# A change to a kernel

A Trainium2 kernel in raw Bass. Each change is traced through the code before it is run; then its result is given, and at the end why.

## The inputs

From the reference program:

~~~python
kernel_name = 'mk_adaln_d1_jaxref_r8_d39bb7'
~~~

The reference program's inputs, by name, type and shape:

~~~text
L0_attn_x: float32 [4, 1024, 128]
L0_attn_w_qkv: float32 [384, 128]
L0_attn_w_proj: float32 [128, 128]
L0_attn_b_proj: float32 [128]
L0_ffn_g1: float32 [128]
L0_ffn_g2: float32 [128]
L0_ffn_wq: float32 [128, 1024]
L0_ffn_wk: float32 [128, 256]
L0_ffn_wv: float32 [128, 256]
L0_ffn_wo: float32 [1024, 128]
L0_ffn_router_w: float32 [128, 8]
L0_ffn_router_b: float32 [8]
L0_ffn_w1: float32 [8, 128, 256]
L0_ffn_w2: float32 [8, 128, 256]
L0_ffn_w3: float32 [8, 256, 128]
L0_c: float32 [4, 128]
L0_wmod: float32 [128, 768]
~~~

## The kernel

This version passes the check below. Parts that the changes do not touch are left out, as marked.

~~~python
from contextlib import ExitStack
import numpy as np
import concourse.bass as bass
from concourse import mybir
F32 = mybir.dt.float32
F16 = mybir.dt.float16
BF16 = mybir.dt.bfloat16
I32 = mybir.dt.int32
U32 = mybir.dt.uint32
ALU = mybir.AluOpType
ACT = mybir.ActivationFunctionType
AX = mybir.AxisListType
P = 128
B, S, D = 4, 1024, 128
NT = S // P
HKV, G, HD = 4, 4, 64
# ... lines 17 to 33 left out
BLOCKS = [(j, i) for bank in OBANK for j in range(NT) for i in bank if i >= j]
SPH = len(BLOCKS) // 4
SPR = G * SPH
VW = 2 * HD + 2
def segments(c):
    out = []
    for at, (j, i) in enumerate(BLOCKS[4 * c:4 * c + 4]):
# ... lines 41 to 45 left out
PIECES = [(i, h) for i in range(NT - 1, -1, -1) for h in range(i // 4 + 1)]
# ... lines 47 to 51 left out
PROJ = {6: ("k", 0), 7: ("k", 1), 8: ("q", 0, 0), 9: ("r", 0, 0), 10: ("q", 0, 1), 11: ("r", 0, 1), 12: ("v",),
# ... lines 53 to 57 left out
def side_work(first, last):
    steps = []
    for s in range(SPR):
        h, c = divmod(s, SPH)
        now = []
        maxima = not (last and h == G - 1)
        if c < 6 and maxima:
            now += [("max", h, *PIECES[2 * c + n]) for n in range(2)]
        if not last and s in PROJ:
            now.append(PROJ[s])
        if not first and s in OUTP:
            now.append(OUTP[s])
        if c == 6 and maxima:
            now.append(("row", h))
        steps.append(now)
    return steps
PROLOGUE = [PROJ[s] for s in sorted(PROJ)] + [("max", G - 1, *p) for p in PIECES] + [("row", G - 1)]
EPILOGUE = [OUTP[s] for s in sorted(OUTP)]
# ... lines 76 to 81 stand in the diff
    return it * len(mine) + sum(1 for k in mine if k < s)
def flat(steps):
    return [e for st in steps for e in st]
def start(it, eng=None):
    if isinstance(it, int) and it == 0:
        return count(PROLOGUE, eng)
    if isinstance(it, int) and it == NKV:
        return start(NKV - 1, eng) + count(flat(side_work(False, True)), eng)
    return it * count(flat(side_work(False, False)), eng) + (count(PROLOGUE, eng) - count(EPILOGUE, eng))
SB = 3
assert all(count(w) % SB == 0 for w in (PROLOGUE, flat(side_work(True, False)), flat(side_work(False, False))))
class Steps:
    def __init__(self, widths):
        self.width = widths
        self.chunks = []
        self.first = []
        for s, w in enumerate(widths):
# ... lines 99 to 104 left out
    def emptied(self, c, bank):
        return (c + 1 - bank) // 2
def build(nc, x, cT, wmod, w_qkvT, w_projT, b_proj, g1, g2, w_kv, w_o, router_w, router_b, w_exp, consts,
          cos_t, sin_t, out):
    ctx = ExitStack()
    with ctx:
        def sb(name, shape, dt=F32):
            return ctx.enter_context(nc.sbuf_tensor(name, shape, dt))
        def sem(name):
            return ctx.enter_context(nc.semaphore(name))
        rows_in = nc.dram_tensor("rows_in", [ETILES * P, DW], F32).ap()
        xnT_d = nc.dram_tensor("xnT_d", [B, P, S], F32).ap()
        rows_out = nc.dram_tensor("rows_out", [NTOK + ETILES * P, D], F32).ap()
        psS = ctx.enter_context(nc.psum_tensor("psS", [P, 2, 1024], F32))
        psT = ctx.enter_context(nc.psum_tensor("psT", [P, 2, 512], F32))
        psO = ctx.enter_context(nc.psum_tensor("psO", [P, 2, 512], F32))
        score_banks = [psS[:, 0, 0:512], psS[:, 0, 512:1024]]
        out_banks = [psS[:, 1, 0:512], psS[:, 1, 512:1024], psO[:, 0, :]]
        side_banks = [psT[:, 0, :], psT[:, 1, :], psO[:, 1, :]]
        psTf = psT[:, :, :].rearrange("p a b -> p (a b)")
        cst = sb("cst", [P, 3 * P + 48 + 2 * ETILES + NTT])
        ident, maskf = cst[:, 0:P], cst[:, P:2 * P]
# ... lines 127 to 138 left out
        earlier = sb("earlier", [P, P], BF16)
# ... lines 140 to 169 left out
        xn = carve(S)
# ... lines 171 to 174 left out
        n1, sq1, n2, sq2 = (tiles(carve(S)) for _ in range(4))
# ... lines 176 to 247 left out
        n1_V, n1_P, n1_t, n1_T = sem("norm1_vec"), sem("norm1_pool"), sem("norm1_turned"), sem("norm1_T")
        n2_V, n2_P, n2_t, n2_T = sem("norm2_vec"), sem("norm2_pool"), sem("norm2_turned"), sem("norm2_T")
# ... lines 250 to 252 left out
        xn_out = sem("xn_out")
# ... lines 254 to 256 left out
        r_sum, r_hi, r_lo, qk_in = sem("rotated"), sem("high_halves"), sem("low_halves"), sem("qk_in")
# ... lines 258 to 260 left out
        b_scores, b_exp, b_out, b_sum, b_norm, ones_set = (sem("b_scores"), sem("b_exp"), sem("b_out"), sem("b_sum"),
                                                           sem("b_norm"), sem("ones_set"))
# ... lines 263 to 281 left out
        N1V, N1P, N2V, N2P = 6, 4, 9, 9
# ... lines 283 to 292 left out
        def m_xs(k):
            return exp_xs[:, k * DW:k * DW + D]
        def psE(k):
            return psS[:, k // 2, (k % 2) * 512:(k % 2) * 512 + 512]
        @block.sync
        def _(sp):
            def load_nat(b):
                sp.dma_start(x_nat[:, :, :], x[b].rearrange("(j p) e -> p j e", p=P)).then_inc(xnat_in, 16)
            def load_row(b):
                sp.dma_start(x_row, x[b].rearrange("(p j) e -> p j e", p=P)).then_inc(xrow_in, 16)
            load_nat(0)
            n = 0
            for dst, src in ((cst[:, :], consts), (cs[:, :], cT), (wm[:, :], wmod), (wqkv[:, :], w_qkvT),
                             (wproj[:, :], w_projT), (bpb[:, :], b_proj.partition_broadcast(P)),
                             (gb1[:, :], g1.partition_broadcast(P)), (gb2[:, :], g2.partition_broadcast(P)),
                             (rbb[:, :], router_b.partition_broadcast(P)), (rw[:, :], router_w),
                             (cosb[:, :, :], cos_t), (sinb[:, :, :], sin_t)):
# ... lines 310 to 331 stand in the diff
            def load_wo(it, p):
                sp.dma_start(wo[:, p, :], w_o[it % HKV]).then_inc(wo_in[p], 16)
            def spread_qk(n, p):
                def move(dst, src):
                    sp.dma_start(dst, src).then_inc(qk_in, 16)
                sp.wait_ge(r_hi, 3 * n + 1)
                sp.wait_ge(r_lo, 3 * n + 1)
                move(kA[0:HD, p, :], kB[0:HD, p, :])
                move(kA[HD:P, p, :], kC[0:HD, p, :])
                move(kC[HD:P, p, :], kB[0:HD, p, :])
                sp.wait_ge(r_hi, 3 * n + 3)
                for h in range(2):
                    src = qhi[HD * h:HD * h + HD, :, :]
                    move(qB[0:HD, p, h::2, :], src)
                    move(qA[HD:P, p, h::2, :], src)
                sp.wait_ge(r_lo, 3 * n + 3)
                for h in range(2):
                    move(qA[0:HD, p, h::2, :], qlo[HD * h:HD * h + HD, :, :])
            def spread_row(read, p, g):
# ... lines 351 to 361 stand in the diff
                    load_round(it + 2, p)
                work = [e for e in flat(side_work(first, last)) if reader(e) == "A"]
                def row_of(h):
                    return start(it, "A") + work.index(("row", h)) + 1
                spread_row(row_of(0), p, 1)
                spread_row(row_of(1), p, 2)
                if not last:
                    spread_qk(it + 1, 1 - p)
                spread_row(row_of(2), p, 3)
                if not last:
                    spread_row(row_of(3), 1 - p, 0)
                if not first and not last:
                    sp.wait_ge(wo_used, it)
                    load_wo(it + 1, 1 - p)
            round_loads(0, 0, True, False, True)
            with sp.Fori(1, NKV - 3, 2) as it:
                round_loads(it, 1, False, False, True)
# ... lines 379 to 382 left out
            sp.wait_ge(e_slot, 1)
            sp.wait_ge(scat, 16 * NTT)
            def load_tile(k, u):
                e = sp.value_load(texp[0:1, bass.ds(u, 1)], min_val=0, max_val=E - 1)
                sp.dma_start(m_w(k), w_exp[bass.ds(e, 1)].rearrange("o p n -> (o p) n")).then_inc(slot_in[k], 16)
                sp.dma_start(exp_xs[:, k * DW:(k + 1) * DW], rows_in[bass.ds(u * P, P), :]).then_inc(slot_in[k], 16)
            for k in range(SLOTS):
                load_tile(k, k)
            with sp.Fori(0, ROUNDS - 1) as r:
                for k in range(SLOTS):
                    sp.wait_ge(m_y, r * SLOTS + k + 1)
                    load_tile(k, (r + 1) * SLOTS + k)
            for k in range(SLOTS):
                sp.wait_ge(m_out[k], 16 * ROUNDS)
            for b in range(B):
                sp.dma_start(yg[b], rows_out[b * S:(b + 1) * S, :].rearrange("(p j) d -> p j d", p=P)).then_inc(gath[b], 16)
            for b in range(B):
                if b < 2:
                    sp.wait_ge(fin_P, b + 1)
                else:
                    sp.wait_ge(fin, b - 1)
                sp.dma_start(out[b].rearrange("(p j) e -> p j e", p=P), yg[b]).then_inc(out_done, 16)
            sp.wait_ge(out_done, 16 * B)
        @block.gpsimd
        def _(pool):
# ... lines 408 to 415 left out
            def power(dst, st):
                return pool.tensor_tensor(dst[:, :], st[:, 3, :], mhalf, ALU.pow)
            def norm1(c, part):
                if part == 0:
                    pool.wait_ge(n1_V, N1V * c + 3)
                    pool.tensor_tensor(sq1, n1, n1, ALU.mult).then_inc(n1_P, 1)
                elif part == 1:
                    pool.wait_ge(n1_V, N1V * c + 5)
                    power(rstd1, st1).then_inc(n1_P, 1)
                else:
                    pool.wait_ge(n1_V, N1V * c + 6)
# ... lines 427 to 431 left out
            def norm2(c, part):
                xb, hb = x1[:, c, :, :], hres[:, c, :, :]
                if part == 0:
                    pool.wait_ge(a_proj_used, NT * (c + 1))
                    pool.sem_inc(waited, 1)
                    pool.tensor_tensor(xb, xb, bc_mod(c, 2), ALU.mult).then_inc(n2_P, 1)
                    pool.wait_ge(n2_P, N2P * c + 1)
                    pool.wait_ge(xrow_in, 16 * c + 16)
                    pool.sem_inc(waited, 1)
                    pool.tensor_tensor(xb, xb, x_row, ALU.add).then_inc(n2_P, 1)
                elif part == 1:
                    pool.wait_ge(n2_V, N2V * c + 3)
                    pool.tensor_tensor(sq2, n2, n2, ALU.mult).then_inc(n2_P, 1)
                elif part == 2:
                    pool.wait_ge(n2_V, N2V * c + 5)
                    power(rstd2, st2).then_inc(n2_P, 1)
                elif part == 3:
                    pool.wait_ge(n2_V, N2V * c + 6)
                    pool.sem_inc(waited, 1)
                    pool.tensor_tensor(n2, n2, bc_mod(c, 4), ALU.mult).then_inc(n2_P, 1)
                    pool.wait_ge(n2_P, N2P * c + 5)
                    pool.sem_inc(waited, 1)
                    pool.tensor_tensor(hb, n2, bc_mod(c, 3), ALU.add).then_inc(n2_P, 1)
                    pool.wait_ge(n2_P, N2P * c + 6)
                    pool.sem_inc(waited, 1)
                    pool.tensor_tensor(sq2, hb, hb, ALU.mult).then_inc(n2_P, 1)
                elif part == 4:
                    pool.wait_ge(n2_V, N2V * c + 8)
                    power(rstd2, st2).then_inc(n2_P, 1)
                else:
                    pool.wait_ge(n2_V, N2V * c + 9)
                    pool.tensor_tensor(n2, n2, bc_row(gb1[:, :]), ALU.mult).then_inc(n2_P, 1)
            def norms(b, first, last):
                for which, part in ((2, 0), (1, 0), (2, 1), (1, 1), (2, 2), (1, 2), (2, 3), (2, 4), (2, 5)):
                    if which == 1 and not last:
                        norm1(b + 1, part)
                    if which == 2 and not first:
                        norm2(b - 1, part)
            pool.wait_ge(mod_cp, B + 1)
            pool.wait_ge(zero_in, 16)
            for part in range(3):
                norm1(0, part)
            norms(0, True, False)
# ... lines 475 to 482 stand in the diff
                last = max(VEC_AT[e] for e in PROJ_V if (e[0] == "k" if c == 0 else e[0] in "qr" and e[1] == c - 1))
                pool.wait_ge(side_V, base + last + 1)
                pool.tensor_tensor(rp1[0:rows, t, :], rp1[0:rows, t, :], rp2[0:rows, t, :], ALU.add).then_inc(r_sum, 1)
            def low_half(c, n, p):
                t = (0, 1, 0)[c]
                pool.wait_ge(r_hi, 3 * n + c + 1)
                if c == 0:
                    pool.tensor_tensor(kC[0:HD, p, :], rp1[0:HD, t, :], kB[0:HD, p, :], ALU.subtract).then_inc(r_lo, 1)
                else:
# ... lines 492 to 502 stand in the diff
                for s in range(SPR):
                    if s not in LOW_V:
                        pool.wait_ge(b_hi, it * SPR + s + 1)
                        pool.tensor_tensor(pl[:, s % 4, :], pf[:, s % 4, :], ph[:, s % 4, :], ALU.subtract).then_inc(lo_P, 1)
                    if not last:
                        if s in SUM_AT:
                            rotated(SUM_AT[s], it + 1, start(it, "V"), 1 - p)
                        if s in LOW_AT:
                            low_half(LOW_AT[s], it + 1, 1 - p)
            pool_round(0, 0, True, False)
            with pool.Fori(1, NKV - 1, 2) as it:
                pool_round(it, 1, False, False)
                pool_round(it + 1, 0, False, False)
            pool_round(NKV - 1, 1, False, True)
            pool.wait_ge(rt_var, 1)
            for b in range(B):
                pool.tensor_tensor(rstd4[:, b, :], st4[:, b, 1, :], mhalf, ALU.pow).then_inc(rt_rstd, 1)
# ... lines 520 to 535 left out
        def _(act):
            def attend(s, a, it, scale):
# ... lines 538 to 542 left out
                for k in range(s.n + 2):
                    if k < s.n:
                        act.wait_ge(a.M, it * s.n + k + 1)
                        w = s.width[k] * P
                        act.activation(prob[:, k % 3, 0:w], psS[:, k % 2, 0:w], ACT.Exp,
                                       bias=(nmax if scale == 1.0 else nmaxs)[:, k % 4:k % 4 + 1], scale=scale,
                                       accum_out=sums[:, k:k + 1]).then_inc(a.E, 1)
                    if k >= 2:
                        for c in range(s.first[k - 2], s.first[k - 1]):
                            if c % 2 == 0:
                                turned(k - 2, c)
            act.wait_ge(const_in, 16 * NCONST)
            act.activation(ce[:, :], cs[:, :], ACT.Exp, scale=-1.0).then_inc(mod_e, 1)
            def qkv_in(b):
                act.wait_ge(n1_t, b + 1)
                act.activation(hT, psS[:, 0, :], ACT.Copy).then_inc(n1_T, 1)
                act.wait_ge(a_qkv, 3 * b + 1)
                act.activation(qT, psS[:, 1, :], ACT.Copy).then_inc(a_qkv_cp, 1)
                act.wait_ge(a_qkv, 3 * b + 2)
# ... lines 562 to 573 stand in the diff
            qkv_in(1)
            for b in range(1, B - 1):
                attend(stepsA, attA, b, A_SCALE)
                qkv_in(b + 1)
# ... lines 578 to 584 stand in the diff
                if e[0] == "turn":
                    c, h = divmod(e[1], 2)
                    ins = act.activation(aT[:, c, h * 512:(h + 1) * 512], src, ACT.Copy)
                else:
                    g = (e[1] + 1) % 2
                    ins = act.activation(hrow[:, g, :], src[0:NT, 0:P], ACT.Copy)
                ins.then_inc(side_A, 1)
            p0 = list(PROLOGUE)
            for i, e in enumerate(p0):
                if reader(e) == "A":
                    read(e, i % SB, i + 1, 0)
            def high_probs(it, s):
                act.wait_ge(b_exp, it * SPR + s + 1)
                act.activation(ph[:, s % 4, :], pf[:, s % 4, :], ACT.Copy).then_inc(b_hi, 1)
            def act_round(it, p, first, last):
                steps = side_work(first, last)
                i = 0
                for s in range(SPR):
                    act.wait_ge(b_scores, it * SPR + s + 1)
                    act.activation(pf[:, s % 4, :], score_banks[s % 2], ACT.Exp).then_inc(b_exp, 1)
                    if s > 0:
                        high_probs(it, s - 1)
                    elif not first:
                        high_probs(it - 1, SPR - 1)
                    for e in steps[s]:
# ... lines 610 to 615 stand in the diff
                act_round(it + 1, 0, False, False)
            act_round(NKV - 1, 1, False, True)
            high_probs(NKV - 1, SPR - 1)
            for i, e in enumerate(EPILOGUE):
                if reader(e) == "A":
                    read(e, i % SB, start(NKV) + i + 1, 0)
            for b in range(B):
                act.wait_ge(rt_t, b + 1)
                if b >= 2:
                    act.wait_ge(rt_mm, b - 1)
                act.activation(hfT[:, b % 2, :], psS[:, b % 2, :], ACT.Copy).then_inc(rt_T, 1)
            act.wait_ge(rt_d, 1)
            act.activation(sm2[:, :], sm1[:, :], ACT.Exp).then_inc(rt_e, 1)
            with act.Fori(0, ROUNDS) as rr:
                for k in range(SLOTS):
                    act.wait_ge(m_u, rr * SLOTS + k + 1)
                    act.activation(m_hv[:, k % 4, :], m_uv[:, k % 4, :], ACT.Gelu).then_inc(m_h, 1)
        @block.tensor
        def _(pe):
            def attend(s, a, it, scores, values):
                def turn(k):
                    pe.wait_ge(a.E, it * s.n + k + 1)
                    for c in range(s.first[k], s.first[k + 1]):
# ... lines 639 to 643 left out
                        for j in range(n):
                            last = pe.transpose(psT[:, c % 2, j * P:(j + 1) * P],
                                                prob[:, k % 3, (lo + j) * P:(lo + j + 1) * P], ident)
                        last.then_inc(a.T, 1)
# ... lines 648 to 665 left out
            for b in range(B):
                pe.wait_ge(mod_lhs, b + 1)
                if b >= 2:
                    pe.wait_ge(mod_cp, b - 1)
                for h in range(2):
                    mm = pe.matmul(psS[:, b % 2, h * 512:h * 512 + 3 * D], scB[:, b, :], wm[:, h * 3 * D:(h + 1) * 3 * D],
                                   start=True, stop=True)
                mm.then_inc(mod_mm, 1)
            def qkv_of(b):
                pe.wait_ge(n1_P, N1P * (b + 1))
                for j in range(NT):
                    last = pe.transpose(psS[:, 0, j * P:(j + 1) * P], n1[:, j, :], ident)
                last.then_inc(n1_t, 1)
                pe.wait_ge(n1_T, b + 1)
                for k, dst in ((0, psS[:, 1, :]), (1, psS[:, 0, :])):
                    for h in range(2):
                        mm = pe.matmul(dst[:, h * 512:(h + 1) * 512], wqkv[:, k * D:(k + 1) * D], hT[:, h * 512:(h + 1) * 512],
                                       start=True, stop=True)
                    mm.then_inc(a_qkv, 1)
# ... lines 685 to 695 stand in the diff
                pe.wait_ge(a_qkv_cp, 3 * b + 3)
                def scoresA(i):
                    for h in range(2):
                        mm = pe.matmul(psS[:, i % 2, h * 512:(h + 1) * 512], qT[:, i * P:(i + 1) * P],
                                       kT[:, h * 512:(h + 1) * 512], start=True, stop=True)
                    return mm
                def projA(i):
                    pe.wait_ge(a_onorm, b * NT + i + 1)
                    pe.matmul(psO[:, i % 2, 256:256 + D], Oj[:, i % 2, :], wproj[:, :], start=True, stop=True).then_inc(a_proj, 1)
                def valuesA(i):
                    if i >= 2:
                        pe.wait_ge(a_proj_used, b * NT + i - 1)
                    for j in range(NT):
                        mm = pe.matmul(psO[:, i % 2, 0:D], probT[:, i % 3, j * P:(j + 1) * P], va[:, j, :],
                                       start=(j == 0), stop=(j == NT - 1))
                    mm.then_inc(attA.PV, 1)
                    if i >= 1:
                        projA(i - 1)
                attend(stepsA, attA, b, scoresA, valuesA)
                projA(NT - 1)
            qkv_of(0)
            attention(0)
            qkv_of(1)
            with pe.Fori(1, B - 1) as b:
                attention(b)
                qkv_of(b + 1)
# ... lines 722 to 728 stand in the diff
                if kind in "kqrv":
                    if e == ("k", 0):
                        pe.wait_ge(loads_in[p], 32 * (n // 2) + 32)
                    if kind == "v":
                        for j in range(NT):
                            mm = pe.matmul(dst[:, j * HD:(j + 1) * HD], xs[:, p, j * P:(j + 1) * P], wkv[:, p, W_V:W_V + HD],
                                           start=True, stop=True)
                        return mm
                    h = e[-1]
                    w0 = W_K if kind == "k" else (2 * e[1] + (kind == "r")) * P
                    return pe.matmul(dst, wkv[:, p, w0:w0 + P], xs[:, p, h * 512:(h + 1) * 512], start=True, stop=True)
                if kind == "max":
                    g, i, h = (e[1] + 1) % G, e[2], e[3]
                    if g == 0 and (i, h) == PIECES[0]:
                        pe.wait_ge(qk_in, 144 * n + 144)
                    w = min(4, i + 1 - 4 * h) * P
                    diag = h == i // 4
                    mm = pe.matmul(dst[:, 0:w], qA[:, p, g, i * P:(i + 1) * P], kC[:, p, h * 512:h * 512 + w],
                                   start=True, stop=not diag)
                    if diag:
                        mm = pe.matmul(dst[:, w - P:w], identh[:, :], maskh[:, :], start=False, stop=True)
                    return mm
                if kind == "row":
                    g = (e[1] + 1) % G
                    pe.wait_ge(max_ready, n * G + g + 1)
                    return pe.transpose(dst[0:NT, 0:P], hmax[:, g % 2, :], ident)
                if kind == "turn":
                    c, h = divmod(e[1], 2)
                    for i in range(4):
                        mm = pe.transpose(dst[:, i * P:(i + 1) * P], att[:, p, 4 * h + i, c * P:(c + 1) * P], ident)
                    return mm
                for j in range(4):
                    for c in range(2):
                        mm = pe.matmul(dst[:, j * D:(j + 1) * D],
# ... lines 763 to 773 left out
            def side(entries, i, base, p, it):
                e = entries[i]
                before(entries, i, base)
                bank = i % SB
# ... lines 778 to 787 left out
                mm = fill(e, bank, (1 - p) if (nxt or prev) else p, it + 1 if nxt else it)
# ... lines 789 to 795 left out
            def scoresB(it, p, s):
# ... lines 797 to 799 left out
                for j, i0, n, at in segments(c):
                    dst = score_banks[s % 2][:, at * P:(at + n) * P]
                    diag = i0 == j
                    pe.matmul(dst, kA[:, p, j * P:(j + 1) * P], qA[:, p, g, i0 * P:(i0 + n) * P], start=True, stop=False)
                    mm = pe.matmul(dst, kB[0:HD + 1, p, j * P:(j + 1) * P], qB[0:HD + 1, p, g, i0 * P:(i0 + n) * P],
                                   start=False, stop=not diag)
                    if diag:
                        mm = pe.matmul(dst[:, 0:P], identh[:, :], maskt[:, :], start=False, stop=True)
                mm.then_inc(b_scores, 1)
            def values_parts(it, p, s):
                g, c = divmod(s, SPH)
                def part(lo, hi):
                    for n in range(lo, hi):
                        at = 4 * c + n
                        j, i = BLOCKS[at]
                        bank = i // 3
                        first = BLOCKS[at - 1][1] // 3 != bank or at == 0
                        last = at == len(BLOCKS) - 1 or BLOCKS[at + 1][1] // 3 != bank
                        if first and not (isinstance(it, int) and it == 0 and g == 0):
                            pe.wait_ge(b_read, 3 * (it * G + g) - 2 + bank)
                        dst = out_banks[bank][:, (i % 3) * VW:(i % 3 + 1) * VW]
                        pe.matmul(dst, ph[:, s % 4, n * P:(n + 1) * P], vb[:, p, j, :],
                                  start=first, stop=False, skip_group_check=True)
                        mm = pe.matmul(dst[:, 0:HD + 1], pl[:, s % 4, n * P:(n + 1) * P], vb[:, p, j, 0:HD + 1],
                                       start=False, stop=last, skip_group_check=True)
                        if last:
                            mm.then_inc(b_out, 1)
                def first_part():
                    eng = "V" if s in LOW_V else "P"
                    pe.wait_ge({"V": lo_V, "P": lo_P}[eng], lows(it, s, eng) + 1)
# ... lines 830 to 837 stand in the diff
                work = flat(steps)
                base = {"V": start(it, "V"), "A": start(it, "A"), "n": start(it)}
                i = 0
                for s in range(SPR):
                    if s >= 2 or not first:
                        pe.wait_ge(b_exp, it * SPR + s - 1)
                    scoresB(it, p, s)
                    n = len(steps[s])
                    todo = [lambda k=k: side(work, k, base, p, it) for k in range(i, i + n)]
                    i += n
                    parts = []
                    if s >= 3:
                        parts = values_parts(it, p, s - 3)
                    elif not first:
                        parts = values_parts(it - 1, 1 - p, SPR + s - 3)
                    if n == 1:
                        order = parts[0:1] + parts[1:2] + todo
# ... lines 855 to 869 left out
            def turn_rows(b):
# ... lines 871 to 873 left out
                for j in range(NT):
                    last = pe.transpose(psS[:, b % 2, j * P:(j + 1) * P], hf[:, b, j, 0:D], ident)
                last.then_inc(rt_t, 1)
# ... lines 877 to 887 left out
            pe.matmul(psO[:, 0, 0:B * 16], earlier[:, :], row_sum16[:, :], start=True, stop=True)
            pe.matmul(psO[:, 1, 0:B * 16], every[:, :], row_sum16[:, :], start=True, stop=True).then_inc(rt_cnt, 1)
            pe.wait_ge(e_oh, 1)
            pe.matmul(psS[:, 0, 0:NE], earlier[:, :], ohm16[:, :], start=True, stop=True)
            pe.matmul(psS[:, 1, 0:NE], every[:, :], ohm16[:, :], start=True, stop=True).then_inc(e_rank, 1)
            pe.wait_ge(e_slot, 1)
            def step(rr, k, ahead, behind):
                t = rr * SLOTS + k
                if ahead:
# ... lines 897 to 899 left out
                    pe.transpose(psT[:, k % 2, 0:P], m_xs(k2), ident).then_inc(m_xT, 1)
# ... lines 901 to 910 left out
            def second(t, k, reused):
# ... lines 912 to 914 left out
                for c in range(2):
                    mm = pe.matmul(psO[:, k % 2, 0:P], m_hv[:, k % 4, c * P:(c + 1) * P],
                                   m_w(k)[:, 2 * HID + c * D:2 * HID + (c + 1) * D], start=(c == 0), stop=(c == 1))
                mm.then_inc(m_y, 1)
            for k in range(2):
                pe.wait_ge(slot_in[k], 32)
                pe.transpose(psT[:, k, 0:P], m_xs(k), ident).then_inc(m_xT, 1)
# ... lines 922 to 931 left out
        def _(v):
# ... lines 933 to 941 left out
            def attend(s, a, it, scale, norm):
                for k in range(s.n + 2):
                    if k < s.n:
                        w = s.width[k] * P
                        v.wait_ge(a.S, it * s.n + k + 1)
                        ins = v.tensor_reduce(nmax[:, k % 4:k % 4 + 1], psS[:, k % 2, 0:w], AX.X, ALU.max, negate=True)
# ... lines 948 to 963 left out
            v.tensor_copy(identh[:, :], ident)
# ... lines 965 to 967 left out
            v.memset(vb[:, :, :, HD], 1.0).then_inc(ones_set, 1)
            v.memset(vb[:, :, :, HD + 1], 0.0).then_inc(ones_set, 1)
# ... lines 970 to 977 left out
            for b in range(B):
                v.wait_ge(mod_mm, b + 1)
                v.tensor_copy(mod[:, b, :].rearrange("p (h n) -> p h n", h=2),
                              psS[:, b % 2, :].rearrange("p (h n) -> p h n", h=2)[:, :, 0:3 * D]).then_inc(mod_cp, 1)
# ... lines 982 to 993 left out
            def centred(n, per, c, src, dst, st, part):
# ... lines 995 to 999 left out
                else:
                    v.wait_ge(n, at + 2)
                    v.tensor_tensor(dst, src, bc_tok(st[:, 1, :]), ALU.add).then_inc(n, 1)
# ... lines 1003 to 1006 left out
            def norm1(c, part):
                if part < 2:
                    if part == 0:
                        v.wait_ge(xnat_in, 16 * c + 16)
                    centred(n1_V, N1V, c, x_nat, n1, st1, part)
                elif part == 2:
                    v.wait_ge(n1_P, N1P * c + 1)
                    variance(n1_V, N1V * c + 3, sq1, st1, LN_EPS)
                else:
                    v.wait_ge(n1_P, N1P * c + 2)
                    v.tensor_tensor(n1, n1, bc_tok(rstd1[:, :]), ALU.mult).then_inc(n1_V, 1)
            def norm2(c, part):
                if part < 2:
                    if part == 0:
                        v.wait_ge(n2_P, N2P * c + 2)
                    centred(n2_V, N2V, c, x1[:, c, :, :], n2, st2, part)
                elif part == 2:
                    v.wait_ge(n2_P, N2P * c + 3)
                    variance(n2_V, N2V * c + 3, sq2, st2, LN_EPS)
                elif part == 3:
                    v.wait_ge(n2_P, N2P * c + 4)
                    v.tensor_tensor(n2, n2, bc_tok(rstd2[:, :]), ALU.mult).then_inc(n2_V, 1)
                elif part == 4:
                    v.wait_ge(n2_P, N2P * c + 7)
                    variance(n2_V, N2V * c + 6, sq2, st2, RMS_EPS)
                else:
                    v.wait_ge(n2_P, N2P * c + 8)
                    v.tensor_tensor(n2, hres[:, c, :, :], bc_tok(rstd2[:, :]), ALU.mult).then_inc(n2_V, 1)
            NORM_AT = {0: (1, 0), 1: (1, 1), 2: (2, 0), 3: (2, 1), 4: (1, 2), 5: (2, 2), 6: (1, 3), 7: (2, 3)}
            def attention(b, first, last):
                def normA(k):
                    i = k - 3
                    if 0 <= i < NT:
# ... lines 1040 to 1042 left out
                        v.tensor_scalar(Oj[:, i % 2, :], psO[:, i % 2, 0:D], rsum[:, i:i + 1], None, ALU.mult).then_inc(a_onorm, 1)
                    i = k - 4
                    if 0 <= i < NT:
                        v.wait_ge(a_proj, b * NT + i + 1)
                        v.tensor_tensor(x1[:, b, i, :], psO[:, i % 2, 256:256 + D], bpb[:, :], ALU.add).then_inc(a_proj_used, 1)
                    which, part = NORM_AT.get(k, (0, 0))
                    if which == 1 and not last:
                        norm1(b + 1, part)
                    if which == 2 and not first:
                        norm2(b - 1, part)
                attend(stepsA, attA, b, A_SCALE, normA)
                normA(NT + 2)
                normA(NT + 3)
                if not first:
                    norm2(b - 1, 4)
                    norm2(b - 1, 5)
            for part in range(4):
                norm1(0, part)
            attention(0, True, False)
            with v.Fori(1, B - 1) as b:
                attention(b, False, False)
# ... lines 1064 to 1071 stand in the diff
            def read(e, bank, full, p, it, own):
                v.wait_ge(side_full, full)
                src = side_banks[bank]
                kind = e[0]
                if kind == "k":
                    h = slice(e[1] * 512, (e[1] + 1) * 512)
                    v.tensor_tensor(rp1[0:HD, 0, h], src[0:HD, :], cosb[0:HD, 1, h], ALU.mult)
                    ins = v.tensor_tensor(rp2[0:HD, 0, h], src[HD:P, :], sinb[HD:P, 1, h], ALU.mult)
                elif kind == "v":
                    both = src.rearrange("p (j d) -> p j d", d=HD)
                    v.tensor_copy(vb[:, p, :, 0:HD], both).then_inc(v_hi, 1)
                    v.wait_ge(v_hi, it + 1)
                    ins = v.tensor_tensor(vb[:, p, :, HD + 2:VW], both, vb[:, p, :, 0:HD], ALU.subtract)
                elif kind in "qr":
                    h = slice(e[2] * 512, (e[2] + 1) * 512)
                    dst, tab = (rp1, cosb) if kind == "q" else (rp2, sinb)
                    if e == ("q", 1, 0):
                        v.wait_ge(r_lo, 3 * it + 1)
                    ins = v.tensor_tensor(dst[:, 1 - e[1], h], src, tab[:, 0, h], ALU.mult)
# ... lines 1091 to 1097 left out
                else:
                    row = (it // HKV if not isinstance(it, int) else it // HKV)
                    dst = hres[:, row, 4 * e[1]:4 * e[1] + 4, :].rearrange("p j d -> p (j d)")
                    ins = v.tensor_tensor(dst, dst, src, ALU.add)
# ... lines 1102 to 1106 left out
            def norm(it, p, g, bank, part):
                n = 3 * (it * G + g) + bank
                m = len(OBANK[bank])
                at = slice(3 * bank, 3 * bank + m)
                o = out_banks[bank][:, 0:m * VW].rearrange("p (i d) -> p i d", d=VW)
                dst = att[:, p, at, g * HD:(g + 1) * HD]
                if part == 0:
                    v.wait_ge(b_out, n + 1)
                    v.reciprocal(oinv[:, at], o[:, :, HD]).then_inc(b_sum, 1)
                    v.tensor_copy(dst, o[:, :, HD + 2:VW]).then_inc(b_sum, 1)
                elif part == 1:
                    v.wait_ge(b_sum, 2 * n + 2)
                    v.tensor_tensor(dst, dst, o[:, :, 0:HD], ALU.add).then_inc(b_read, 1)
                else:
                    v.wait_ge(b_read, n + 1)
                    v.tensor_tensor(dst, dst, oinv[:, at].unsqueeze(2).to_broadcast([P, m, HD]), ALU.mult).then_inc(b_norm, 1)
            def low_probs(it, s):
                v.wait_ge(b_hi, it * SPR + s + 1)
                v.tensor_tensor(pl[:, s % 4, :], pf[:, s % 4, :], ph[:, s % 4, :], ALU.subtract).then_inc(lo_V, 1)
            def high_half(c, n, p):
                v.wait_ge(r_sum, 3 * n + c + 1)
                t = (0, 1, 0)[c]
                if c == 0:
                    v.tensor_copy(kB[0:HD, p, :], rp1[0:HD, t, :]).then_inc(r_hi, 1)
                else:
                    v.tensor_copy(qhi[:, c - 1, :], rp1[:, t, :]).then_inc(r_hi, 1)
            own = 0
            for i, e in enumerate(PROLOGUE):
                if reader(e) == "V":
                    read(e, i % SB, i + 1, 0, 0, own)
# ... lines 1137 to 1142 stand in the diff
                for s in range(SPR):
                    h, c = divmod(s, SPH)
                    between = []
                    if s >= 1 and s - 1 in LOW_V:
                        between.append(lambda s=s: low_probs(it, s - 1))
                    if s == 0 and not first and SPR - 1 in LOW_V:
                        between.append(lambda: low_probs(it - 1, SPR - 1))
                    if c >= 6:
                        between.append(lambda h=h, c=c: norm(it, p, h, 0, c % 3))
                    elif h > 0:
                        between.append(lambda h=h, c=c: norm(it, p, h - 1, 1 + c // 3, c % 3))
                    elif not first:
                        between.append(lambda c=c: norm(it - 1, 1 - p, G - 1, 1 + c // 3, c % 3))
                    if s in HIGH_AT and not last:
                        between.append(lambda s=s: high_half(HIGH_AT[s], it + 1, 1 - p))
                    for e in steps[s]:
                        if reader(e) == "V":
# ... lines 1160 to 1172 left out
            for bank in (1, 2):
                for part in range(3):
                    norm(NKV - 1, 1, G - 1, bank, part)
# ... lines 1176 to 1215 left out
            for b in range(B):
                if b == 0:
                    ch(v.memset(carry[:, 0, :], 0.0))
                else:
                    ch(v.tensor_tensor(carry[:, b, :], carry[:, b - 1, :], psO[:, 1, (b - 1) * 16:b * 16], ALU.add))
            ch(v.tensor_tensor(start_c, carry[:, :, :], psO[:, 0, 0:B * 16].rearrange("p (b a) -> p b a", b=B), ALU.add))
# ... lines 1222 to 1240 left out
            in_tile = psS[:, 0, 0:NE].rearrange("p (e n) -> p e n", e=E)
            of_tile = psS[:, 1, 0:NE].rearrange("p (e n) -> p e n", e=E)
# ... lines 1243 to 1267 left out
            def rows(k, stored):
                v.tensor_copy(m_xTs[:, k % 4, :], psT[:, k % 2, 0:P]).then_inc(m_xTc, 1)
                k %= SLOTS
                if stored is not None:
                    v.wait_ge(m_out[k], 16 * stored)
                v.tensor_copy(back[:, k:k + 1], exp_xs[:, k * DW + D:(k + 1) * DW])
            def outputs(t, k):
                v.wait_ge(m_y, t + 1)
                v.tensor_copy(m_yv[:, k, :], psO[:, k % 2, 0:P]).then_inc(m_yc, 1)
# ... lines 1277 to 1367 left out
~~~

## The check

Each version is built for the chip and then run in the instruction-level simulator with its race detector on. The run must end, and the outputs must be finite and agree with the reference within bounds. A version can fail by a data race, a semaphore race, a deadlock, NaN or inf, wrong values, a read of memory that it has not written, or a refusal by the build. The simulator fills memory that was never written with NaN and refuses most reads of bytes that still belong to an earlier tile.

## Change 1, to the kernel above

~~~diff
--- before.py
+++ after.py
@@ -76,6 +76,7 @@
 def count(entries, eng=None):
     return sum(1 for e in entries if eng is None or reader(e) == eng)
 HIGH_AFTER = {("r", 0, 0): 0, ("v",): 1, ("r", 1, 1): 2}
+NORM_AFTER = {("k", 1): 2, ("r", 0, 0): 3, ("v",): 4, ("r", 1, 1): 5}
 LOW_V = [s for s in range(SPR) if s % 3 == 0]
 def lows(it, s, eng):
     mine = [k for k in range(SPR) if (k in LOW_V) == (eng == "V")]
@@ -310,22 +311,6 @@
                 sp.dma_start(dst, src).then_inc(const_in, 16)
                 n += 1
             assert n == NCONST
-            load_row(0)
-            sp.wait_ge(n1_V, 3)
-            load_nat(1)
-            for b in range(B):
-                if b < B - 2:
-                    sp.wait_ge(n1_V, N1V * (b + 1) + 3)
-                    load_nat(b + 2)
-                if b > 0:
-                    sp.wait_ge(n2_T, b)
-                    sp.dma_start(xnT_d[b - 1], xn).then_inc(xn_out, 16)
-                if b < B - 1:
-                    sp.wait_ge(n2_P, N2P * b + 2)
-                    load_row(b + 1)
-            sp.wait_ge(n2_T, B)
-            sp.dma_start(xnT_d[B - 1], xn).then_inc(xn_out, 16)
-            sp.wait_ge(xn_out, 16 * B)
             def load_round(it, p):
                 sp.dma_start(xs[:, p, :], xnT_d[it // HKV]).then_inc(loads_in[p], 16)
                 sp.dma_start(wkv[:, p, :], w_kv[it % HKV]).then_inc(loads_in[p], 16)
@@ -351,11 +336,29 @@
                 sp.wait_ge(side_A, read)
                 sp.dma_start(qB[HD:HD + 1, p, g, :].rearrange("o (i t) -> o i t", t=P),
                              hrow[:, g % 2, :]).then_inc(row_in, 16)
-            for it in range(2):
-                load_round(it, it)
-                load_wo(it, it)
+            load_row(0)
+            sp.wait_ge(n1_V, 3)
+            load_nat(1)
+            for b in range(B):
+                if b < B - 2:
+                    sp.wait_ge(n1_V, N1V * (b + 1) + 3)
+                    load_nat(b + 2)
+                if b == B - 1:
+                    sp.wait_ge(xn_out, 16 * (B - 2))
+                    for it in range(2):
+                        load_round(it, it)
+                        load_wo(it, it)
+                if b > 0:
+                    sp.wait_ge(n2_T, b)
+                    sp.dma_start(xnT_d[b - 1], xn).then_inc(xn_out, 16)
+                if b < B - 1:
+                    sp.wait_ge(n2_P, N2P * b + 2)
+                    load_row(b + 1)
             spread_qk(0, 0)
+            sp.wait_ge(n2_T, B)
+            sp.dma_start(xnT_d[B - 1], xn).then_inc(xn_out, 16)
             spread_row(start(0, "A"), 0, 0)
+            sp.wait_ge(xn_out, 16 * B)
             def round_loads(it, p, first, last, ahead):
                 if ahead:
                     sp.wait_ge(projected, it + 1)
@@ -475,8 +478,6 @@
             with pool.Fori(1, B - 1) as b:
                 norms(b, False, False)
             norms(B - 1, False, True)
-            for part in range(6):
-                norm2(B - 1, part)
             def rotated(c, n, base, p):
                 rows = HD if c == 0 else P
                 t = (0, 1, 0)[c]
@@ -492,11 +493,21 @@
                     pool.tensor_tensor(qlo[:, c - 1, :], rp1[:, t, :], qhi[:, c - 1, :], ALU.subtract).then_inc(r_lo, 1)
             PROJ_V = [e for e in PROJ.values() if e[0] in "kqr"]
             VEC_AT = {e: i for i, e in enumerate(x for x in PROLOGUE if reader(x) == "V")}
-            pool.wait_ge(xn_out, 16 * B)
+            norm2(B - 1, 0)
+            pool.wait_ge(n2_P, N2P * (B - 1) + 2)
             pool.memset(kB[HD:HD + 1, :, :], 1.0).then_inc(ones_set, 1)
-            for c in range(3):
-                rotated(c, 0, 0, 0)
-                low_half(c, 0, 0)
+            pool.wait_ge(ones_set, 3)
+            norm2(B - 1, 1)
+            rotated(0, 0, 0, 0)
+            norm2(B - 1, 2)
+            low_half(0, 0, 0)
+            norm2(B - 1, 3)
+            rotated(1, 0, 0, 0)
+            norm2(B - 1, 4)
+            low_half(1, 0, 0)
+            rotated(2, 0, 0, 0)
+            norm2(B - 1, 5)
+            low_half(2, 0, 0)
             def pool_round(it, p, first, last):
                 VEC_AT.clear()
                 VEC_AT.update({e: i for i, e in enumerate(x for x in flat(side_work(first, last)) if reader(x) == "V")})
@@ -562,12 +573,12 @@
                 act.activation(kT, psS[:, 0, :], ACT.Copy).then_inc(a_qkv_cp, 1)
                 act.wait_ge(a_qkv, 3 * b + 3)
                 act.activation(va.rearrange("p j d -> p (j d)"), psTf, ACT.Copy).then_inc(a_qkv_cp, 1)
-            def input2(c, stored):
+            def input2(c, stored, bank=psO[:, :, :].rearrange("d a n -> d (a n)")):
                 act.wait_ge(n2_t, c + 1)
                 if stored:
                     act.wait_ge(xn_out, 16 * c)
                 act.activation(xn.rearrange("d (p j) -> d j p", j=NT),
-                               psO[:, :, :].rearrange("d a n -> d (a n)").rearrange("d (j p) -> d j p", p=P),
+                               bank.rearrange("d (j p) -> d j p", p=P),
                                ACT.Copy).then_inc(n2_T, 1)
             qkv_in(0)
             attend(stepsA, attA, 0, A_SCALE)
@@ -578,7 +589,7 @@
                 input2(b - 1, b > 1)
             attend(stepsA, attA, B - 1, A_SCALE)
             input2(B - 2, True)
-            input2(B - 1, True)
+            input2(B - 1, True, psS[:, 0, :])
             def read(e, bank, full, p):
                 act.wait_ge(side_full, full)
                 src = side_banks[bank]
@@ -610,6 +621,7 @@
                         if reader(e) == "A":
                             read(e, i % SB, start(it) + i + 1, 1 - p)
                         i += 1
+            act.wait_ge(xn_out, 16 * B)
             act_round(0, 0, True, False)
             with act.Fori(1, NKV - 1, 2) as it:
                 act_round(it, 1, False, False)
@@ -685,11 +697,12 @@
                 for j in range(NT):
                     mm = pe.matmul(psTf[:, j * P:(j + 1) * P], hT[:, j * P:(j + 1) * P], wqkv[:, 2 * D:3 * D], start=True, stop=True)
                 mm.then_inc(a_qkv, 1)
-            def turn_input2(c, used):
+            def turn_input2(c, used, bank=None):
                 pe.wait_ge(a_proj_used, used)
                 pe.wait_ge(n2_P, N2P * (c + 1))
                 for j in range(NT):
-                    last = pe.transpose(psO[:, j // 4, (j % 4) * P:(j % 4 + 1) * P], n2[:, j, :], ident)
+                    dst = psO[:, j // 4, (j % 4) * P:(j % 4 + 1) * P] if bank is None else bank[:, j * P:(j + 1) * P]
+                    last = pe.transpose(dst, n2[:, j, :], ident)
                 last.then_inc(n2_t, 1)
                 pe.wait_ge(n2_T, c + 1)
             def attention(b):
@@ -722,7 +735,6 @@
                 turn_input2(b - 1, NT * (b + 1))
             attention(B - 1)
             turn_input2(B - 2, NT * B)
-            turn_input2(B - 1, NT * B)
             def fill(e, bank, p, n):
                 dst = side_banks[bank]
                 kind = e[0]
@@ -830,8 +842,10 @@
                     part(0, 2)
                 return [first_part, lambda: part(2, 4)]
             zero = {"V": 0, "A": 0, "n": 0}
-            pe.wait_ge(ones_set, 3)
             for i in range(len(PROLOGUE)):
+                if PROLOGUE[i][0] == "max" and PROLOGUE[i - 1][0] != "max":
+                    turn_input2(B - 1, NT * B, psS[:, 0, :])
+                    pe.wait_ge(ones_set, 3)
                 side(PROLOGUE, i, zero, 1, -1)
             def pe_round(it, p, first, last):
                 steps = side_work(first, last)
@@ -1064,8 +1078,7 @@
             attention(B - 1, False, True)
             norm2(B - 1, 0)
             v.wait_ge(n2_t, B - 1)
-            for part in range(1, 6):
-                norm2(B - 1, part)
+            norm2(B - 1, 1)
             v.wait_ge(ones_set, 3)
             v.memset(pmax[:, :, :, :], -3e38).then_inc(ones_set, 1)
             v.wait_ge(ones_set, 4)
@@ -1137,6 +1150,8 @@
                     own += 1
                 if e in HIGH_AFTER:
                     high_half(HIGH_AFTER[e], 0, 0)
+                if e in NORM_AFTER:
+                    norm2(B - 1, NORM_AFTER[e])
             def vec_round(it, p, first, last):
                 steps = side_work(first, last)
                 i, own = 0, 0
~~~

### Trace

1. The hunks in order.
- `NORM_AFTER` is added. It keys V's norm2 parts 2 to 5 to the prologue reads `("k",1)`, `("r",0,0)`, `("v",)` and `("r",1,1)`.
- sp: the x-load loop moves below the helpers. `load_round`/`load_wo` for rounds 0 and 1 go inside it at b=3, behind `xn_out` 32. The last `xnT_d` store follows `spread_qk(0, 0)`, and `xn_out` 64 follows `spread_row`.
- pool: norm2(3) is split between the `rotated`/`low_half` calls. The kB memset waits on `n2_P` 29 instead of `xn_out` 64, and a wait on `ones_set` 3 is added.
- act: `input2` takes a bank, and batch 3 reads `psS[:, 0, :]`. `xn_out` 64 is awaited before round 0.
- pe: `turn_input2(3)` targets `psS[:, 0, :]` and runs before the first "max" entry, with the `ones_set` 3 wait after it.
- V: only parts 0 and 1 of norm2(3) come before the pmax memset; parts 2 to 5 go into the prologue.

2. sp loop, B=4.
- b=0: `n1_V` 9, load_nat(2), `n2_P` 2, load_row(1).
- b=1: `n1_V` 15, load_nat(3), `n2_T` 1, store 0, `n2_P` 11, load_row(2).
- b=2: `n2_T` 2, store 1, `n2_P` 20, load_row(3).
- b=3: `xn_out` 32, loads, `n2_T` 3, store 2.

Only two stores have been issued when 32 is awaited, so 32 means both landed in full. Rounds 0 and 1 read `xnT_d[it // HKV]`, which is row 0 both times, and row 0 is written by store 0. Store 2 writes another row. The DRAM read is ordered by `sp.wait_ge(xn_out, 16 * (B - 2))`.

3. Can the earlier loads overwrite something live in xs, wkv or wo? Their placement is left out, so aliasing cannot be settled directly. What precedes them is `n2_P` 20. That needs pool's norm2(2,0) after `a_proj_used` 24, so V has finished attention(2)'s last projection read and norm1(3), which is placed at k up to 6. x_nat and sq1 are therefore free by then. No printed line shows an overlap with attention(3)'s buffers.

4. pool counts for norm2(3), base 27. Part 0 gives 28 and 29, part 1 gives 30, part 2 gives 31, part 3 gives 32 to 34, part 4 gives 35, part 5 gives 36. V's counts by the waits: parts 0 and 1 reach 30, part 2 reaches 32, part 3 gives 33, part 4 gives 35, part 5 gives 36. The memset's wait on 29 follows part 0's two instructions, so it does not block on V.

5. Is there a cycle between V and pool?
- V: norm2(3,0) on `n2_P` 29, then `n2_t` 3, part 1 (30), then `ones_set` 3. Pool's memset needs only 29, so 3 arrives.
- Pool part 1 on `n2_V` 30 gives `n2_P` 30. `rotated(0)` needs the two k reads.
- V reads k0 and k1, then part 2 on `n2_P` 30 is met. Pool's `rotated(0)` gives `r_sum` 1; pool part 2 on `n2_V` 32 gives 31.
- V reads q00 and r00; `high_half(0)` on `r_sum` 1; part 3 on 31 gives 33. Pool's `low_half(0)` on `r_hi` 1, then part 3 on 33 gives 34.
- V reads q01, r01 and v; `high_half(1)` needs `r_sum` 2 from `rotated(1)`, which needs reads up to r01, all earlier than v. V part 4 on 34 gives 35.
- Pool part 4 on `n2_V` 35 gives 35, then `low_half(1)` and `rotated(2)`.
- V's `("q", 1, 0)` waits on `r_lo` 1, already given. After r11, `high_half(2)` on `r_sum` 3 comes from `rotated(2)`, which pool places before its part 5. V part 5 on `n2_P` 35 gives 36; pool part 5 gives 36, then `low_half(2)`.

The tail of `PROJ` is left out; `HIGH_AFTER` ending with r11 fits r11 being last. No cycle appears.

6. pe and act. After attention(3), `turn_input2(2)` waits on `n2_P` 27, increments `n2_t` to 3 and waits on `n2_T` 3. Act's `input2(2)` needs `xn_out` 32, which is available. Then the projections run; `("k",0)` waits on `loads_in[0]` 32, two DMAs issued at b=3 with no dependency on the prologue. At the first max the condition on `PROLOGUE[i - 1][0]` is true exactly once. `n2_P` 36 needs only projection reads, all filled before. Act's `input2(3)` comes before its prologue reads, and needs `n2_t` 4 and `xn_out` 48. Store 2 was issued before `spread_qk`, so 48 arrives. PE gets `n2_T` 4.

7. sp's tail: `spread_qk(0, 0)` needs `r_hi` 3 and `r_lo` 3, both reachable by step 5. Its 3+4+2 = 9 DMAs give `qk_in` 144, the value the first max waits on. Only then does sp wait on `n2_T` 4, which needs nothing further from it. Store 3 and `spread_row` follow. No hang.

8. PSUM. Does the transpose into `psS[:, 0, :]` meet an old reader? Attention(3)'s scores there were read by V before `a_proj_used` 32 and by act before `n2_T` 3; PE has waited on both. Its new reader is act's `input2(3)`. The next writer, scoresB(0), is on PE after `pe.wait_ge(n2_T, c + 1)`. Side banks lie in psT and `psO[:, 1]`, disjoint from psS; `psO[:, 1]` was released by `n2_T` 3. The Trainium skill makes two engines on one bank and quadrant an error, and these orders exclude it. Each 128-column transpose stays inside one bank, and both forms of `bank` are [128, 1024].

9. `ones_set`: V gives 1 and 2, pool gives 3, and V's fourth increment stands behind `v.wait_ge(ones_set, 3)`. PE's delayed wait still precedes scoresB's use of `kB[0:HD + 1]`. The projections read only xs and wkv; identh and maskh are first needed at max. The memset covers partition 64, while `high_half(0)` writes `kB[0:HD]`.

10. norm2 data. V overwrites n2 in part 1 after `n2_t` 3, when the earlier transpose has read it. sq2, rstd2, hres and n2 pass between V and pool through the same n2_V/n2_P values as before. PE reads n2 after 36. xn is overwritten by `input2(3)` only after `xn_out` 48, and store 3 waits on `n2_T` 4.

11. Could round buffers overlap xn, n2 or sq2, which now live longer? rp1, rp2, qhi, qlo, kA, kC, qA and pmax are written while norm2(3) is still running. Their addresses are in lines left out. The two new guards are `act.wait_ge(xn_out, 16 * B)` before pf is written and `n2_P` 29 before the kB memset. They cover reuse of xn and of x_row/attention storage. No printed line shows a further overlap, but it remains the open risk.

12. Weighing. Counts, banks and semaphores close with no cycle and no unordered access in the printed lines. The riskiest new PSUM access is the transpose into `psS[:, 0, :]`, closed by PE's waits on `n2_T` 3 before it and 4 after it. The remaining doubt is unseen SBUF aliasing. The forecast is a pass.

Verdict before the run: it passes the check (chance of passing: 74 in 100).

### Result

The version passed the check.

## Why change 1 passed

A near version failed with a data race:

~~~text
RaceCondition: Serialization hazard (Pool instruction with Q7 core 4 writing SBUF partitions 64-79 then Pool instruction with Q7 core 0 writing SBUF partitions 64-79): the earlier instruction is Pool instruction #55 and engine Pool is only synchronized with Pool instructions through #54 when the current instruction issues; two Q7 cores both reading, or both writing, the same 16 SBUF partitions at the same time can corrupt data and hang the Pool engine (seen on trn2 hardware). Make the Pool engine wait for the earlier instruction's completion before it issues the current one.
Earlier instruction:
[cut]
~~~

From that version to this one:

~~~diff
--- before.py
+++ after.py
@@ -495,5 +495,7 @@
             VEC_AT = {e: i for i, e in enumerate(x for x in PROLOGUE if reader(x) == "V")}
             norm2(B - 1, 0)
+            pool.wait_ge(n2_P, N2P * (B - 1) + 2)
             pool.memset(kB[HD:HD + 1, :, :], 1.0).then_inc(ones_set, 1)
+            pool.wait_ge(ones_set, 3)
             norm2(B - 1, 1)
             rotated(0, 0, 0, 0)
~~~

The easiest place to break is Pool's kB memset, now set inside norm2(3). `kB[HD:HD + 1, :, :]` starts at partition 64, so it runs on Q7 core 0. norm2's operands are whole 128-partition tiles, whose partitions 64-79 belong to core 4. The message gives the rule: two cores must not both write the same 16 partitions unordered. The Trainium skill's GPSIMD page adds that consecutive Pool instructions are no barrier between cores.

The near version lacked both waits. Its message has core 4 writing, then core 0, with Pool synchronized only through #54. The pair is part 0's `pool.tensor_tensor(xb, xb, x_row, ALU.add)` and the memset: the add itself waits for the multiply before it, which fits #54 and #55, and the two added waits stand only around the memset. The message's listing is cut. `pool.wait_ge(n2_P, N2P * (B - 1) + 2)` waits for 29, that add's completion.

`pool.wait_ge(ones_set, 3)` guards the other side, memset then part 1's sq2 multiply. Part 1's own wait on `n2_V` 30 would not help, since V reaches 30 before its `v.wait_ge(ones_set, 3)`. V supplies 1 and 2 and its increment to 4 stands behind 3, so 3 includes the memset. Removing this wait alone was not run.

Before the change, `xn_out` 64 ordered norm2 before the memset. Afterwards `rotated(0, 0, 0, 0)` waited for V's k reads, which follow V's wait on `ones_set` 3.

On a chip. No chip run of this version is shown, and a pass in the simulator leaves that open.

The trace in hindsight. Steps 4 to 8 carry the forecast; their counts, such as `n2_P` 28 to 36, `n2_V` 30 to 36 and `qk_in` 144, recount correctly. The Q7-core risk was missed. Step 9 compared only the memset's partition with `high_half`'s, not the cores of its Pool neighbours.

Step 11 is false: "The two new guards are `act.wait_ge(xn_out, 16 * B)` ... and `n2_P` 29" omits Pool's own `ones_set` 3. "They cover reuse of xn and of x_row/attention storage" has no printed line behind it for 29: the near run shows that 29 is needed to order the add before the memset across Q7 cores, which the step does not say.

Steps 3 and 11 rested on left-out carve lines, and step 5 partly on `PROJ`'s hidden tail. The pass settles these doubts for the simulator only.

To carry over. When a Pool instruction starting at a nonzero partition is moved between full-height Pool instructions, check for a completion wait on both sides, because the Q7 cores are counted from each operand's start partition.
